# A change to a kernel

A Trainium2 kernel in Tile for eight cores. Each change is traced through the code before it is run; then its result is given, and at the end why.

## The inputs

From the reference program:

~~~python
kernel_name = 'mk_macaron_d1_jaxref_r8_1f7e15'
_drawn_inputs = setup_float32
def setup_float32(seed: int=0):
    np.random.seed(seed)
    _w = jnp.asarray
    def _L0_attn_setup():
        import jax, jax.numpy as jnp
        import numpy as np
        from math import log2, floor
        HEADS = 16
        DIM_HEAD = 64
        SCALE = DIM_HEAD ** (-0.5)
        def _get_slopes(heads):
            def pow2_slopes(n):
                start = 2 ** (-2 ** (-(log2(n) - 3)))
                return [start * start ** i for i in range(n)]
            if log2(heads).is_integer():
                return pow2_slopes(heads)
            c = 2 ** floor(log2(heads))
            return pow2_slopes(c) + pow2_slopes(2 * c)[0::2][:heads - c]
        key = jax.random.key(0)
        k1, k2, k3 = jax.random.split(key, 3)
        b, n, dim = (2, 256, 128)
        inner = HEADS * DIM_HEAD
        x = jax.random.normal(k1, (b, n, dim), dtype=jnp.float32)
        w_qkv = jax.random.normal(k2, (dim, 3 * inner), dtype=jnp.float32) * dim ** (-0.5)
        w_out = jax.random.normal(k3, (inner, dim), dtype=jnp.float32) * inner ** (-0.5)
        b_out = jnp.zeros((dim,), dtype=jnp.float32)
        return {'x': x, 'w_qkv': w_qkv, 'w_out': w_out, 'b_out': b_out}
    _L0_attn_in = _L0_attn_setup()
    def _L0_ffn_setup():
        import jax, jax.numpy as jnp
        import numpy as np
        import math
        BETA = 0.9
        THRESHOLD = 1.0
        NUM_STEPS = 5
        ALPHA = 2.0
        @jax.custom_vjp
        def spike_fn(u):
            return (u > 0).astype(u.dtype)
        def _spike_fwd(u):
            return (spike_fn(u), u)
        def _spike_bwd(u, g):
            s = jnp.pi / 2.0 * ALPHA * u
            return (g * (ALPHA / 2.0) / (1.0 + s * s),)
        spike_fn.defvjp(_spike_fwd, _spike_bwd)
        key = jax.random.key(0)
        k1, k2, k3 = jax.random.split(key, 3)
        n_embd = 128
        x = jax.random.normal(k1, (4, 256, n_embd), dtype=jnp.float32)
        W_fc = jax.random.normal(k2, (4 * n_embd, n_embd), dtype=jnp.float32) / math.sqrt(n_embd)
        W_proj = jax.random.normal(k3, (n_embd, 4 * n_embd), dtype=jnp.float32) / math.sqrt(4 * n_embd)
        return {'x': x, 'W_fc': W_fc, 'W_proj': W_proj}
    _L0_ffn_in = _L0_ffn_setup()
    _d = {'L0_attn_x': _L0_attn_in['x'], 'L0_attn_w_qkv': _L0_attn_in['w_qkv'], 'L0_attn_w_out': _L0_attn_in['w_out'], 'L0_attn_b_out': _L0_attn_in['b_out'], 'L0_ffn_W_fc': _L0_ffn_in['W_fc'], 'L0_ffn_W_proj': _L0_ffn_in['W_proj']}
    _x0 = _d['L0_attn_x']
    _d['L0_attn_x'] = jax.random.normal(jax.random.fold_in(jax.random.key(0), 1), (16, 512, 128), dtype=_x0.dtype)
    del _x0
    return _d
def setup_float32(seed=0):
    import zlib
    import numpy as np
    out = dict(_drawn_inputs(seed))
    spreads = {'L0_attn_b_out': (0.0, 0.1)}
    factors = {}
    for name, (base, spread) in spreads.items():
        noise = np.random.default_rng([zlib.crc32(name.encode()), seed]).standard_normal(out[name].shape)
        drawn = base * np.exp(spread * noise) if base else spread * noise
        out[name] = jnp.asarray(drawn.astype(out[name].dtype))
    for name, factor in factors.items():
        out[name] = (out[name] * factor).astype(out[name].dtype)
    return out
def setup_inputs():
    return {k: jnp.asarray(v).astype(jnp.bfloat16) for k, v in setup_float32(0).items()}
~~~

## The kernel

This version passes the check below.

~~~python
import math
import numpy as np
import ml_dtypes
import concourse.bass as bass
import concourse.tile as tile
from concourse import mybir
BF = mybir.dt.bfloat16
F32 = mybir.dt.float32
OP = mybir.AluOpType
ACTF = mybir.ActivationFunctionType
NCORES = 8
H = 16
LIM0 = 1.0
DH = 64
D = 128
NTOK = 512
EPS = 1e-5
VW = 66
HV = 4
def input_shard_spec():
    return {"L0_attn_x": (("core_a", "core_b", "hbm"), None, None)}
def _slopes():
    start = 2.0 ** (-(2.0 ** -(math.log2(H) - 3)))
    return [start * start**i for i in range(H)]
def _spikes(y):
    mem, cnt, reset = 0.0, 0, 0.0
    for _ in range(5):
        reset = 1.0 if mem > 1.0 else 0.0
        mem = 0.9 * mem + y - reset
        cnt += 1 if mem > 1.0 else 0
    return cnt
def _lif_thresholds():
    ts = []
    for k in range(1, 6):
        lo, hi = 0.0, 3.0
        for _ in range(80):
            mid = 0.5 * (lo + hi)
            if _spikes(mid) >= k:
                hi = mid
            else:
                lo = mid
        ts.append(hi)
    return ts
def _alibi_weights():
    sl = np.array(_slopes())
    w = np.zeros((128, 4, H))
    jl = np.arange(128)[:, None]
    for jb in range(4):
        w[:, jb, :HV] = np.exp(sl[None, :HV] * (jl - 127) + 40.0)
        w[:, jb, HV:] = np.exp(sl[None, HV:] * (jb * 128 + jl - 511) + 40.0)
    return w
def kernel(tc, ins, outs):
    nc = tc.nc
    x, wqkv, wout = ins["L0_attn_x"], ins["L0_attn_w_qkv"], ins["L0_attn_w_out"]
    bout, wfc, wproj = ins["L0_attn_b_out"], ins["L0_ffn_W_fc"], ins["L0_ffn_W_proj"]
    out = outs[0]
    thr = _lif_thresholds()
    sl = _slopes()
    aw = _alibi_weights()
    ident_d = nc.inline_tensor(np.eye(128).astype(ml_dtypes.bfloat16), name="ident_c")
    aw_d = nc.inline_tensor(aw.reshape(128, 64).astype(np.float32), name="alibi_c")
    dec = np.zeros((128, 3, HV, VW))
    for d in range(3):
        for h in range(HV):
            dec[:, d, h, :] = np.exp(-128.0 * (d + 1) * sl[h])
    dec_d = nc.inline_tensor(dec.reshape(128, -1).astype(ml_dtypes.bfloat16), name="decay_c")
    ii, jj = np.arange(NTOK)[:, None], np.arange(NTOK)[None, :]
    rel_np = np.where(jj <= ii, jj - ii, -1e30).astype(np.float32).reshape(4, 128, NTOK).transpose(1, 0, 2).reshape(128, -1)
    rel_d = nc.inline_tensor(np.ascontiguousarray(rel_np), name="rel_c")
    slp_d = nc.inline_tensor(np.tile(np.array(sl, np.float32), (128, 1)), name="slopes_c")
    pid_groups = [list(range(NCORES))]
    units = [(0, 0), (0, 1), (1, 0), (1, 1)]
    with (
        tc.sbuf_pool(name="const", bufs=1) as cp,
        tc.sbuf_pool(name="big", bufs=1) as bp,
        tc.sbuf_pool(name="work", bufs=4) as wp,
        tc.sbuf_pool(name="pp", bufs=4) as ppool,
        tc.sbuf_pool(name="safe", bufs=1) as sfp,
        tc.psum_pool(name="ps_s", bufs=2) as ps_s,
        tc.psum_pool(name="ps_m", bufs=4) as ps_m,
    ):
        xs = bp.tile([128, 2, 2, 2, D], BF, name="xs")
        ident = cp.tile([128, 128], BF, name="ident")
        wfc_s = cp.tile([128, 4, D], BF, name="wfc_s")
        wpj_s = cp.tile([128, 512], BF, name="wpj_s")
        wqkv_s = cp.tile([128, 3072], BF, name="wqkv_s")
        alibi = cp.tile([128, 4, H], F32, name="alibi")
        decay = cp.tile([128, 3, HV, VW], BF, name="decay")
        wout_s = cp.tile([128, 8, D], BF, name="wout_s")
        bias = cp.tile([128, D], BF, name="bias")
        bias10 = cp.tile([128, D], F32, name="bias10")
        mhalf = cp.tile([128, 2], F32, name="mhalf")
        nc.sync.dma_start(out=xs[:, 0], in_=x[0].rearrange("(h p k) d -> p h k d", p=128, k=2))
        nc.scalar.dma_start(out=ident[:], in_=ident_d[:, :])
        nc.scalar.dma_start(out=wfc_s[:], in_=wfc.rearrange("(k p) d -> p k d", p=128))
        nc.scalar.dma_start(out=wpj_s[:], in_=wproj[:, :])
        nc.sync.dma_start(out=alibi[:].rearrange("p a b -> p (a b)"), in_=aw_d[:, :])
        nc.sync.dma_start(out=xs[:, 1], in_=x[1].rearrange("(h p k) d -> p h k d", p=128, k=2))
        for i in range(3):
            nc.sync.dma_start(out=wqkv_s[:, i * 1024:(i + 1) * 1024], in_=wqkv[:, i * 1024:(i + 1) * 1024])
        nc.sync.dma_start(out=bias[:], in_=bout[:].unsqueeze(0).broadcast_to([128, D]))
        nc.sync.dma_start(out=decay[:].rearrange("p a b c -> p (a b c)"), in_=dec_d[:, :])
        nc.sync.dma_start(out=wout_s[:], in_=wout.rearrange("(k p) d -> p k d", p=128))
        nc.gpsimd.memset(mhalf[:], -0.5)
        rot = {"n": 0, "pools": [ps_m, ps_m, ps_s]}
        tags = {id(ps_m): "mm", id(ps_s): "S"}
        def mm_tile(shape, dt):
            pool = rot["pools"][rot["n"] % len(rot["pools"])]
            rot["n"] += 1
            return pool.tile(shape, dt, name=tags[id(pool)])
        wfcT = cp.tile([128, 4, 128], BF, name="wfcT")
        wpjT = cp.tile([128, 4, 128], BF, name="wpjT")
        def prep_w(src, dst):
            pt = mm_tile([128, 4, 128], BF)
            for k in range(4):
                sv = src[:, k] if src is wfc_s else src[:, k * 128:(k + 1) * 128]
                nc.tensor.transpose(pt[:, k], sv, ident[:])
            nc.scalar.copy(out=dst[:], in_=pt[:])
        QT = [bp.tile([128, 8, NTOK], BF, name=f"QT{b}") for b in range(2)]
        KT = [bp.tile([128, 8, NTOK], BF, name=f"KT{b}") for b in range(2)]
        VA = [bp.tile([128, 4, H, VW], BF, name=f"VA{b}") for b in range(2)]
        VX = [[bp.tile([128, 3 - jb, HV, VW], BF, name=f"VX{b}_{jb}") for jb in range(3)] for b in range(2)]
        x0 = {u: bp.tile([128, 2, D], F32, name=f"x0_{u[0]}{u[1]}") for u in units}
        x1 = {u: bp.tile([128, 2, D], F32, name=f"x1_{u[0]}{u[1]}") for u in units}
        x1b = {u: bp.tile([128, 2, D], F32, name=f"x1b_{u[0]}{u[1]}") for u in units}
        x2 = {u: bp.tile([128, 2, D], F32, name=f"x2_{u[0]}{u[1]}") for u in units}
        mine = {u: bp.tile([128, 2, D], BF, name=f"mine{u[0]}{u[1]}") for u in units}
        every = {u: bp.tile([128, 8, 2 * D], BF, name=f"every{u[0]}{u[1]}") for u in units}
        O = {u: bp.tile([128, 2, H, DH], BF, name=f"O{u[0]}{u[1]}") for u in units}
        RC = {u: bp.tile([128, 2, H, 2], F32, name=f"RC{u[0]}{u[1]}") for u in units}
        floor = cp.tile([128, 4, H], F32, name="floor")
        viol = cp.tile([128, 4, 2], F32, name="viol")
        ones = cp.tile([128, 1], F32, name="ones")
        fl_mine = cp.tile([1, 8], F32, name="fl_mine")
        fl_every = cp.tile([1, 8, 8], F32, name="fl_every")
        fl_sum = cp.tile([1, 1], F32, name="fl_sum")
        fl_int = cp.tile([1, 1], mybir.dt.int32, name="fl_int")
        nc.gpsimd.memset(ones[:], 1.0)
        def guard_setup():
            nc.gpsimd.tensor_scalar(out=floor[:], in0=alibi[:], scalar1=math.exp(-70.0), scalar2=math.exp(-58.0),
                                    op0=OP.mult, op1=OP.max)
        def guard(u):
            i = units.index(u)
            g = wp.tile([128, 2, H], F32, name="g")
            nc.vector.tensor_tensor(out=g[:], in0=RC[u][:, :, :, 0], in1=floor[:, 2 * u[1]:2 * u[1] + 2], op=OP.mult)
            nc.vector.tensor_reduce(out=viol[:, i, 0:1], in_=g[:].rearrange("p a b -> p (a b)"), axis=mybir.AxisListType.X, op=OP.max)
            nc.vector.tensor_reduce(out=viol[:, i, 1:2], in_=RC[u][:, :, :, 1], axis=mybir.AxisListType.XY, op=OP.min)
        def guard_send():
            f = cp.tile([128, 4, 2], F32, name="f")
            nc.vector.tensor_scalar(out=f[:, :, 0], in0=viol[:, :, 0], scalar1=LIM0, scalar2=None, op0=OP.is_gt)
            nc.vector.tensor_scalar(out=f[:, :, 1], in0=viol[:, :, 1], scalar1=math.exp(-20.0), scalar2=None, op0=OP.is_lt)
            fp = mm_tile([1, 8], F32)
            nc.tensor.matmul(fp[:], ones[:], f[:].rearrange("p a b -> p (a b)"), start=True, stop=True)
            nc.vector.tensor_copy(out=fl_mine[:], in_=fp[:])
            with tc.collective(replica_groups=pid_groups, shared_outs=[fl_every[:]], sems=1) as cc:
                (recv,) = cc.sems
                cc.remote_dma_broadcast_einops(fl_every[:], fl_mine[:], remote_sem=recv, repeat="R p f -> S p R f")
                cc.wait_inc(recv, 16, acquire=[fl_every[:]])
            nc.vector.tensor_reduce(out=fl_sum[:], in_=fl_every[:], axis=mybir.AxisListType.XY, op=OP.add)
            nc.vector.tensor_copy(out=fl_int[:], in_=fl_sum[:])
        def ln_T(src, eps, eng, nat):
            st = wp.tile([128, 2, 6], F32, name="st")
            mv = wp.tile([128, 2, 2], F32, name="mv")
            rs = wp.tile([128, 2], F32, name="rs")
            ve = wp.tile([128, 2], F32, name="ve")
            xn = wp.tile([128, 2, D], BF, name="xn")
            for k in range(2):
                nc.vector.bn_stats(out=st[:, k], in_=src[:, k])
            for k in range(2):
                nc.vector.bn_aggr(out=mv[:, k], in_=st[:, k])
            nc.vector.tensor_scalar(out=ve[:], in0=mv[:, :, 1], scalar1=eps, scalar2=None, op0=OP.add)
            nc.gpsimd.tensor_tensor(out=rs[:], in0=ve[:], in1=mhalf[:], op=OP.pow)
            yield
            for k in range(2):
                eng.tensor_scalar(out=xn[:, k], in0=src[:, k], scalar1=mv[:, k, 0:1], scalar2=rs[:, k:k + 1],
                                  op0=OP.subtract, op1=OP.mult)
            pt = mm_tile([128, 2, 128], BF)
            for k in range(2):
                nc.tensor.transpose(pt[:, k], xn[:, k], ident[:])
            xT = wp.tile([128, 256], BF, name="xT") if nat is None else nat
            if nat is not None:
                nc.vector.tensor_copy(out=xT[:].rearrange("d (p k) -> d k p", k=2), in_=pt[:])
            else:
                nc.vector.tensor_copy(out=xT[:], in_=pt[:].rearrange("p a b -> p (a b)"))
            yield
            return xT
        def ffn(xT, resid, dst):
            hT = wp.tile([128, 4, 256], BF, name="hT")
            for g in range(2):
                hp = mm_tile([128, 2, 256], F32)
                for k in range(2):
                    nc.tensor.matmul(hp[:, k], wfcT[:, 2 * g + k], xT[:], start=True, stop=True)
                hr = wp.tile([128, 2, 256], BF, name="hr")
                nc.scalar.activation(out=hr[:], in_=hp[:], func=ACTF.Relu)
                nc.vector.tensor_tensor(out=hT[:, 2 * g:2 * g + 2], in0=hr[:], in1=hr[:], op=OP.mult)
                yield
            yp = mm_tile([128, 2, D], F32)
            for k in range(2):
                for f in range(4):
                    nc.tensor.matmul(yp[:, k], hT[:, f, k * 128:(k + 1) * 128], wpjT[:, f], start=f == 0, stop=f == 3)
            for i, t in enumerate(thr):
                nc.vector.scalar_tensor_tensor(out=dst, in0=yp[:], scalar=t, in1=resid if i == 0 else dst,
                                               op0=OP.is_gt, op1=OP.add)
            yield
        xT2 = {u: bp.tile([128, 256], BF, name=f"xT2_{u[0]}{u[1]}") for u in units}
        def stage_pre(u, eng):
            b, half = u
            xu = xs[:, b, half]
            xT = yield from ln_T(xu, EPS, eng, None)
            nc.gpsimd.tensor_scalar(out=x0[u][:], in0=xu, scalar1=10.0, scalar2=None, op0=OP.mult)
            yield from ffn(xT, x0[u][:], x1[u][:])
            yield from ln_T(x1[u][:], 100.0 * EPS, eng, xT2[u])
            nc.gpsimd.tensor_tensor(out=x1b[u][:], in0=x1[u][:], in1=bias10[:].unsqueeze(1).broadcast_to([128, 2, D]), op=OP.add)
        def stage_v(u):
            b, half = u
            xT = xT2[u]
            for k in range(2):
                jb = 2 * half + k
                for g in range(2):
                    pv = mm_tile([128, 8, DH], F32)
                    nc.tensor.matmul(pv[:].rearrange("p a b -> p (a b)"), xT[:, k * 128:(k + 1) * 128],
                                     wqkv_s[:, 2048 + g * 512:2048 + (g + 1) * 512], start=True, stop=True)
                    nc.vector.tensor_tensor(out=VA[b][:, jb, 8 * g:8 * g + 8, 0:64], in0=pv[:],
                                            in1=alibi[:, jb, 8 * g:8 * g + 8].unsqueeze(2).broadcast_to([128, 8, DH]), op=OP.mult)
                    if g == 0:
                        for d in range(3 - jb):
                            nc.gpsimd.tensor_tensor(out=VX[b][jb][:, d], in0=VA[b][:, jb, 0:HV, :], in1=decay[:, d], op=OP.mult)
                    yield
        def qk(u, g):
            b, half = u
            t0 = half * 256
            for w0, dst in ((0, QT[b]), (1024, KT[b])):
                pq = mm_tile([128, 2, 256], F32)
                for k in range(2):
                    p = 2 * g + k
                    nc.tensor.matmul(pq[:, k], wqkv_s[:, w0 + p * 128:w0 + (p + 1) * 128], xT2[u][:], start=True, stop=True)
                nc.any.tensor_copy(out=dst[:, 2 * g:2 * g + 2, t0:t0 + 256], in_=pq[:])
        def s_pair(u, p):
            b, half = u
            if half == 0:
                groups = [[(0, 0, 0, 256), (1, 256, 128, 256)]]
            else:
                groups = [[(3, 0, 384, 512), (0, 128, 256, 512)], [(2, 0, 256, 512), (1, 256, 256, 512)]]
            res = []
            for gi, grp in enumerate(groups):
                n = sum(i1 - i0 for _, _, i0, i1 in grp)
                sp = ps_s.tile([128, 2, 512], F32, name="S")
                for jb, c, i0, i1 in grp:
                    for e in range(2):
                        nc.tensor.matmul(sp[:, e, c:c + i1 - i0], KT[b][64 * e:64 * e + 64, p, jb * 128:(jb + 1) * 128],
                                         QT[b][64 * e:64 * e + 64, p, i0:i1], start=True, stop=True)
                pt = ppool.tile([128, 2, 512], BF, name=f"P{gi}")
                nc.scalar.activation(out=pt[:, :, 0:n], in_=sp[:, :, 0:n], func=ACTF.Exp, scale=DH ** -0.5)
                diags = [0, 256] if half == 0 else [0]
                for c in diags:
                    nc.gpsimd.affine_select(out=pt[:, :, c:c + 128], in_=pt[:, :, c:c + 128], pattern=[[0, 2], [1, 128]],
                                            compare_op=OP.is_ge, fill=0.0, base=0, channel_multiplier=-1)
                res.append(pt)
            return res
        def pcol(half, jb, ib):
            if half == 0:
                return (0, {(0, 0): 0, (0, 1): 128, (1, 1): 256}[(jb, ib)])
            return {(3, 3): (0, 0), (0, 2): (0, 128), (0, 3): (0, 256), (2, 2): (1, 0), (2, 3): (1, 128),
                    (1, 2): (1, 256), (1, 3): (1, 384)}[(jb, ib)]
        def av_pair(u, p, pts):
            b, half = u
            op = ps_m.tile([128, 2, 2, VW], F32, name="mm")
            for k in range(2):
                ib = 2 * half + k
                for e in range(2):
                    h = 2 * p + e
                    for jb in range(ib + 1):
                        gi, c = pcol(half, jb, ib)
                        d = ib - jb
                        rhs = VA[b][:, jb, h] if (h >= HV or d == 0) else VX[b][jb][:, d - 1, h]
                        nc.tensor.matmul(op[:, k, e], pts[gi][:, e, c:c + 128], rhs, start=jb == 0, stop=jb == ib)
            rc = RC[u][:, :, 2 * p:2 * p + 2, :]
            nc.vector.reciprocal(out=rc, in_=op[:, :, :, 64:66])
            nc.vector.tensor_tensor(out=O[u][:, :, 2 * p:2 * p + 2], in0=op[:, :, :, 0:64],
                                    in1=rc[:, :, :, 0:1].broadcast_to([128, 2, 2, DH]), op=OP.mult)
        OTs, zps = {}, {}
        def proj(u, pairs):
            n = len(pairs)
            if pairs[0] == 0:
                OTs[u] = wp.tile([128, 8, 256], BF, name="OT")
            OT = OTs[u]
            pt = mm_tile([128, n, 2, 128], BF)
            for i, p in enumerate(pairs):
                for k in range(2):
                    nc.tensor.transpose(pt[:, i, k], O[u][:, k, 2 * p:2 * p + 2].rearrange("p a b -> p (a b)"), ident[:])
            nc.any.tensor_copy(out=OT[:, pairs[0]:pairs[0] + n], in_=pt[:].rearrange("p a b c -> p a (b c)"))
            if pairs[0] == 0:
                zps[u] = mm_tile([128, 2, D], F32)
            for p in pairs:
                for k in range(2):
                    nc.tensor.matmul(zps[u][:, k], OT[:, p].rearrange("c (t k) -> c k t", k=2)[:, k], wout_s[:, p],
                                     start=p == 0 and k == 0, stop=p == 7, skip_group_check=True)
        def stage_c(u, eng):
            zp = zps[u]
            nc.vector.scalar_tensor_tensor(out=x2[u][:], in0=zp[:], scalar=10.0, in1=x1b[u][:], op0=OP.mult, op1=OP.add)
            yield
            xT = yield from ln_T(x2[u][:], 100.0 * EPS, eng, None)
            acc = wp.tile([128, 2, D], F32, name="acc")
            yield from ffn(xT, x2[u][:], acc[:])
            nc.scalar.mul(out=mine[u][:], in_=acc[:], mul=0.1)
            b, half = u
            with tc.collective(replica_groups=pid_groups, shared_outs=[every[u][:]], sems=1) as cc:
                (recv,) = cc.sems
                cc.remote_dma_broadcast_einops(every[u][:], mine[u][:].rearrange("p k d -> p (k d)"), remote_sem=recv,
                                               repeat="R p f -> S p R f")
                cc.wait_inc(recv, 16, acquire=[every[u][:]])
            for g in range(2):
                nc.sync.dma_start(
                    out=out.rearrange("(r b) (h p k) d -> b h p r (k d)", b=2, h=2, k=2)[b, half][:, 4 * g:4 * g + 4],
                    in_=every[u][:, 4 * g:4 * g + 4])
            yield
        def drain(gen):
            for _ in gen:
                pass
        def chain(*gens):
            for g in gens:
                yield from g
        def step(gen, n):
            for _ in range(n):
                next(gen, None)
        def rr(*gens):
            live = list(gens)
            while live:
                for g in list(live):
                    if next(g, done) is done:
                        live.remove(g)
                    else:
                        yield
        done = object()
        def stage_b(u, filler, per, cuts):
            prev = None
            qk(u, 0)
            for p in range(8):
                if p % 2 == 0 and p < 6:
                    qk(u, p // 2 + 1)
                cur = s_pair(u, p)
                step(filler, per)
                if prev is not None:
                    av_pair(u, p - 1, prev)
                    for c in cuts:
                        if c[-1] == p - 1:
                            proj(u, c)
                prev = cur
            av_pair(u, 7, prev)
            drain(filler)
            proj(u, cuts[-1])
            guard(u)
        def safe_path():
            rel = sfp.tile([128, 4, NTOK], F32, name="rel")
            slp = sfp.tile([128, 8, 2], F32, name="slp")
            nc.sync.dma_start(out=rel[:].rearrange("p a b -> p (a b)"), in_=rel_d[:, :])
            nc.sync.dma_start(out=slp[:].rearrange("p a b -> p (a b)"), in_=slp_d[:, :])
            for b in range(2):
                for jb in range(4):
                    for g in range(2):
                        pv = mm_tile([128, 8, DH], F32)
                        nc.tensor.matmul(pv[:].rearrange("p a b -> p (a b)"), xT2[(b, jb // 2)][:, (jb % 2) * 128:(jb % 2 + 1) * 128],
                                         wqkv_s[:, 2048 + g * 512:2048 + (g + 1) * 512], start=True, stop=True)
                        nc.vector.tensor_copy(out=VA[b][:, jb, 8 * g:8 * g + 8, 0:64], in_=pv[:])
            for b in range(2):
                with tc.For_i(0, 8, 1) as p:
                    qs, ks = sfp.tile([128, NTOK], BF, name="qs"), sfp.tile([128, NTOK], BF, name="ks")
                    vs = sfp.tile([128, 4, 2, DH], BF, name="vs")
                    os_ = sfp.tile([128, 4, 2, DH], BF, name="os_")
                    nc.vector.tensor_copy(out=qs[:].unsqueeze(1), in_=QT[b][:, bass.ds(p, 1), :])
                    nc.vector.tensor_copy(out=ks[:].unsqueeze(1), in_=KT[b][:, bass.ds(p, 1), :])
                    for jb in range(4):
                        nc.vector.tensor_copy(out=vs[:, jb], in_=VA[b][:, jb, bass.ds(2 * p, 2), 0:64])
                    for e in range(2):
                        for ib in range(4):
                            n = (ib + 1) * 128
                            sp = ps_s.tile([128, NTOK], F32, name="S")
                            nc.tensor.matmul(sp[:, 0:n], qs[64 * e:64 * e + 64, ib * 128:(ib + 1) * 128],
                                             ks[64 * e:64 * e + 64, 0:n], start=True, stop=True)
                            s = sfp.tile([128, NTOK], F32, name="s_safe")
                            mx = sfp.tile([128, 2], F32, name="mx")
                            pe = sfp.tile([128, NTOK], BF, name="p_safe")
                            nc.vector.tensor_tensor(out=s[:, 0:n], in0=rel[:, ib, 0:n],
                                                    in1=slp[:, bass.ds(p, 1), e].broadcast_to([128, n]), op=OP.mult)
                            nc.vector.scalar_tensor_tensor(out=s[:, 0:n], in0=sp[:, 0:n], scalar=DH ** -0.5, in1=s[:, 0:n],
                                                           op0=OP.mult, op1=OP.add)
                            nc.vector.tensor_reduce(out=mx[:, 0:1], in_=s[:, 0:n], axis=mybir.AxisListType.X, op=OP.max)
                            nc.vector.tensor_scalar(out=s[:, 0:n], in0=s[:, 0:n], scalar1=mx[:, 0:1], scalar2=None, op0=OP.subtract)
                            nc.scalar.activation(out=pe[:, 0:n], in_=s[:, 0:n], func=ACTF.Exp, accum_out=mx[:, 1:2])
                            nc.vector.reciprocal(out=mx[:, 1:2], in_=mx[:, 1:2])
                            pt = ps_m.tile([128, 4, 128], BF, name="mm")
                            for jb in range(ib + 1):
                                nc.tensor.transpose(pt[:, jb], pe[:, jb * 128:(jb + 1) * 128], ident[:])
                            pts = sfp.tile([128, 4, 128], BF, name="pt_safe")
                            nc.vector.tensor_copy(out=pts[:, 0:ib + 1], in_=pt[:, 0:ib + 1])
                            op = ps_m.tile([128, DH], F32, name="mm")
                            for jb in range(ib + 1):
                                nc.tensor.matmul(op[:], pts[:, jb], vs[:, jb, e], start=jb == 0, stop=jb == ib)
                            nc.vector.tensor_scalar(out=os_[:, ib, e], in0=op[:], scalar1=mx[:, 1:2], scalar2=None, op0=OP.mult)
                    for ib in range(4):
                        nc.vector.tensor_copy(out=O[(b, ib // 2)][:, ib % 2, bass.ds(2 * p, 2), :], in_=os_[:, ib])
            for u in units:
                proj(u, (0, 1, 2, 3))
                proj(u, (4, 5, 6, 7))
                drain(stage_c(u, nc.vector))
        prep_w(wfc_s, wfcT)
        prep_w(wpj_s, wpjT)
        for b in range(2):
            nc.gpsimd.memset(VA[b][:, :, :, 65:66], 1.0)
        a0, a1 = stage_pre(units[0], nc.vector), stage_pre(units[1], nc.vector)
        step(a0, 1)
        for b in range(2):
            nc.gpsimd.tensor_copy(out=VA[b][:, :, :, 64:65], in_=alibi[:].unsqueeze(3))
        nc.gpsimd.tensor_scalar(out=bias10[:], in0=bias[:], scalar1=10.0, scalar2=None, op0=OP.mult)
        guard_setup()
        step(a0, 2)
        while next(a0, done) is not done:
            next(a1, None)
        rot["pools"] = [ps_m]
        cut2 = [(0, 1, 2, 3), (4, 5, 6, 7)]
        cut3 = [(0, 1, 2, 3), (4, 5, 6), (7,)]
        v0 = stage_v(units[0])
        stage_b(units[0], chain(v0, rr(a1), stage_v(units[1]), stage_pre(units[2], nc.gpsimd)), 3, cut2)
        stage_b(units[1], rr(stage_c(units[0], nc.vector), chain(stage_v(units[2]), stage_pre(units[3], nc.gpsimd))), 3, cut2)
        stage_b(units[2], rr(stage_c(units[1], nc.vector), stage_v(units[3])), 2, cut2)
        stage_b(units[3], stage_c(units[2], nc.vector), 2, cut3)
        rot["pools"] = [ps_m, ps_s]
        guard_send()
        drain(stage_c(units[3], nc.vector))
        bad = nc.values_load(fl_int[:])
        with tc.If(bad > 0):
            safe_path()
~~~

## The check

Each version is built for the chip and then run in the instruction-level simulator with its race detector on. The run must end, and the outputs must be finite and agree with the reference within bounds. A version can fail by a data race, a semaphore race, a deadlock, NaN or inf, wrong values, a read of memory that it has not written, or a refusal by the build. The simulator fills memory that was never written with NaN and refuses most reads of bytes that still belong to an earlier tile. Tile gives a tile its slot at its first write; tiles of one tag take their slots in the order in which the code first writes them, while other ready work may be reordered; a deadlock over slots is found when the kernel is built.

## Change 1, to the kernel above

~~~diff
--- before.py
+++ after.py
@@ -77,7 +77,8 @@
         tc.sbuf_pool(name="pp", bufs=4) as ppool,
         tc.sbuf_pool(name="safe", bufs=1) as sfp,
         tc.psum_pool(name="ps_s", bufs=2) as ps_s,
-        tc.psum_pool(name="ps_m", bufs=4) as ps_m,
+        tc.psum_pool(name="ps_o", bufs=2) as ps_o,
+        tc.psum_pool(name="ps_m", bufs=2) as ps_m,
     ):
         xs = bp.tile([128, 2, 2, 2, D], BF, name="xs")
         ident = cp.tile([128, 128], BF, name="ident")
@@ -102,8 +103,8 @@
         nc.sync.dma_start(out=decay[:].rearrange("p a b c -> p (a b c)"), in_=dec_d[:, :])
         nc.sync.dma_start(out=wout_s[:], in_=wout.rearrange("(k p) d -> p k d", p=128))
         nc.gpsimd.memset(mhalf[:], -0.5)
-        rot = {"n": 0, "pools": [ps_m, ps_m, ps_s]}
-        tags = {id(ps_m): "mm", id(ps_s): "S"}
+        rot = {"n": 0, "pools": [ps_m, ps_o, ps_s]}
+        tags = {id(ps_m): "mm", id(ps_s): "S", id(ps_o): "Op"}
         def mm_tile(shape, dt):
             pool = rot["pools"][rot["n"] % len(rot["pools"])]
             rot["n"] += 1
@@ -235,6 +236,14 @@
                     p = 2 * g + k
                     nc.tensor.matmul(pq[:, k], wqkv_s[:, w0 + p * 128:w0 + (p + 1) * 128], xT2[u][:], start=True, stop=True)
                 nc.any.tensor_copy(out=dst[:, 2 * g:2 * g + 2, t0:t0 + 256], in_=pq[:])
+            yield
+        def stage_vqk(u):
+            v = stage_v(u)
+            for g in range(4):
+                next(v, None)
+                yield
+                yield from qk(u, g)
+            yield from v
         def s_pair(u, p):
             b, half = u
             if half == 0:
@@ -264,7 +273,7 @@
                     (1, 2): (1, 256), (1, 3): (1, 384)}[(jb, ib)]
         def av_pair(u, p, pts):
             b, half = u
-            op = ps_m.tile([128, 2, 2, VW], F32, name="mm")
+            op = ps_o.tile([128, 2, 2, VW], F32, name="Op")
             for k in range(2):
                 ib = 2 * half + k
                 for e in range(2):
@@ -278,25 +287,24 @@
             nc.vector.reciprocal(out=rc, in_=op[:, :, :, 64:66])
             nc.vector.tensor_tensor(out=O[u][:, :, 2 * p:2 * p + 2], in0=op[:, :, :, 0:64],
                                     in1=rc[:, :, :, 0:1].broadcast_to([128, 2, 2, DH]), op=OP.mult)
-        OTs, zps = {}, {}
-        def proj(u, pairs):
-            n = len(pairs)
-            if pairs[0] == 0:
-                OTs[u] = wp.tile([128, 8, 256], BF, name="OT")
-            OT = OTs[u]
-            pt = mm_tile([128, n, 2, 128], BF)
-            for i, p in enumerate(pairs):
-                for k in range(2):
-                    nc.tensor.transpose(pt[:, i, k], O[u][:, k, 2 * p:2 * p + 2].rearrange("p a b -> p (a b)"), ident[:])
-            nc.any.tensor_copy(out=OT[:, pairs[0]:pairs[0] + n], in_=pt[:].rearrange("p a b c -> p a (b c)"))
-            if pairs[0] == 0:
-                zps[u] = mm_tile([128, 2, D], F32)
-            for p in pairs:
-                for k in range(2):
-                    nc.tensor.matmul(zps[u][:, k], OT[:, p].rearrange("c (t k) -> c k t", k=2)[:, k], wout_s[:, p],
-                                     start=p == 0 and k == 0, stop=p == 7, skip_group_check=True)
+        def proj(u, last=False):
+            OT = wp.tile([128, 8, 256], BF, name="OT")
+            for g in range(2):
+                pt = mm_tile([128, 4, 2, 128], BF)
+                for i in range(4):
+                    p = 4 * g + i
+                    for k in range(2):
+                        nc.tensor.transpose(pt[:, i, k], O[u][:, k, 2 * p:2 * p + 2].rearrange("p a b -> p (a b)"), ident[:])
+                nc.any.tensor_copy(out=OT[:, 4 * g:4 * g + 4], in_=pt[:].rearrange("p a b c -> p a (b c)"))
+                yield
+            zp = mm_tile([128, 2, D], F32)
+            for k in range(2):
+                for p in range(8):
+                    nc.tensor.matmul(zp[:, k], OT[:, p].rearrange("c (t k) -> c k t", k=2)[:, k], wout_s[:, p],
+                                     start=p == 0, stop=p == 7)
+            return zp
         def stage_c(u, eng):
-            zp = zps[u]
+            zp = yield from proj(u)
             nc.vector.scalar_tensor_tensor(out=x2[u][:], in0=zp[:], scalar=10.0, in1=x1b[u][:], op0=OP.mult, op1=OP.add)
             yield
             xT = yield from ln_T(x2[u][:], 100.0 * EPS, eng, None)
@@ -332,23 +340,16 @@
                     else:
                         yield
         done = object()
-        def stage_b(u, filler, per, cuts):
+        def stage_b(u, filler, per):
             prev = None
-            qk(u, 0)
             for p in range(8):
-                if p % 2 == 0 and p < 6:
-                    qk(u, p // 2 + 1)
                 cur = s_pair(u, p)
                 step(filler, per)
                 if prev is not None:
                     av_pair(u, p - 1, prev)
-                    for c in cuts:
-                        if c[-1] == p - 1:
-                            proj(u, c)
                 prev = cur
             av_pair(u, 7, prev)
             drain(filler)
-            proj(u, cuts[-1])
             guard(u)
         def safe_path():
             rel = sfp.tile([128, 4, NTOK], F32, name="rel")
@@ -400,31 +401,30 @@
                     for ib in range(4):
                         nc.vector.tensor_copy(out=O[(b, ib // 2)][:, ib % 2, bass.ds(2 * p, 2), :], in_=os_[:, ib])
             for u in units:
-                proj(u, (0, 1, 2, 3))
-                proj(u, (4, 5, 6, 7))
                 drain(stage_c(u, nc.vector))
         prep_w(wfc_s, wfcT)
         prep_w(wpj_s, wpjT)
         for b in range(2):
-            nc.gpsimd.memset(VA[b][:, :, :, 65:66], 1.0)
-        a0, a1 = stage_pre(units[0], nc.vector), stage_pre(units[1], nc.vector)
-        step(a0, 1)
+            nc.vector.memset(VA[b][:, :, :, 65:66], 1.0)
+        pre = [stage_pre(u, nc.vector) for u in units]
+        for i in range(6):
+            for j in range(4):
+                if 0 <= i - j:
+                    step(pre[j], 1)
         for b in range(2):
-            nc.gpsimd.tensor_copy(out=VA[b][:, :, :, 64:65], in_=alibi[:].unsqueeze(3))
+            nc.scalar.copy(out=VA[b][:, :, :, 64:65], in_=alibi[:].unsqueeze(3))
+        drain(pre[0])
+        step(pre[1], 1)
+        f0 = stage_vqk(units[0])
+        step(f0, 2)
+        rot["pools"] = [ps_m]
+        guard_setup()
         nc.gpsimd.tensor_scalar(out=bias10[:], in0=bias[:], scalar1=10.0, scalar2=None, op0=OP.mult)
-        guard_setup()
-        step(a0, 2)
-        while next(a0, done) is not done:
-            next(a1, None)
-        rot["pools"] = [ps_m]
-        cut2 = [(0, 1, 2, 3), (4, 5, 6, 7)]
-        cut3 = [(0, 1, 2, 3), (4, 5, 6), (7,)]
-        v0 = stage_v(units[0])
-        stage_b(units[0], chain(v0, rr(a1), stage_v(units[1]), stage_pre(units[2], nc.gpsimd)), 3, cut2)
-        stage_b(units[1], rr(stage_c(units[0], nc.vector), chain(stage_v(units[2]), stage_pre(units[3], nc.gpsimd))), 3, cut2)
-        stage_b(units[2], rr(stage_c(units[1], nc.vector), stage_v(units[3])), 2, cut2)
-        stage_b(units[3], stage_c(units[2], nc.vector), 2, cut3)
-        rot["pools"] = [ps_m, ps_s]
+        stage_b(units[0], rr(chain(f0, pre[1], stage_vqk(units[1])), chain(pre[2], pre[3])), 3)
+        stage_b(units[1], rr(chain(stage_vqk(units[2])), stage_c(units[0], nc.vector)), 3)
+        stage_b(units[2], rr(stage_vqk(units[3]), stage_c(units[1], nc.vector)), 3)
+        stage_b(units[3], stage_c(units[2], nc.vector), 2)
+        rot["pools"] = [ps_m, ps_s, ps_o]
         guard_send()
         drain(stage_c(units[3], nc.vector))
         bad = nc.values_load(fl_int[:])
~~~

### Trace

1. The hunks in order.
 - Pools: `ps_m` goes from 4 to 2 buffers; a new `ps_o` with 2, tag "Op".
 - `rot`/`tags`: small PSUM tiles rotate over "mm", "Op", "S".
 - `qk` becomes a generator; `stage_vqk` interleaves it with `stage_v` (QT, KT, VA, VX).
 - `av_pair` takes its accumulator from "Op".
 - `proj` becomes a generator returning `zp`; `stage_c` runs it.
 - `stage_b` loses its `qk` and `proj` calls and the `cuts`.
 - `safe_path` loses its two `proj` calls.
 - Main sequence: the VA memset moves to vector, the alibi column copy to scalar, four `stage_pre` generators are staggered, `drain(pre[0])` and two steps of `f0` run, and only then come `guard_setup` and the `bias10` write.

2. PSUM space. "S" is [128,2,512] F32, 4 KiB or two banks, times 2 = 4 banks. "Op" is at most one bank, times 2 = 2. "mm" is one bank, times 2 = 2. The total is 8 of 8 banks. The largest shapes through `mm_tile` are [128,2,256] F32 = 2048 B, [128,8,64] F32 = 2048 B and [128,4,2,128] BF = 2048 B; each is one bank. It fits exactly.

3. Does any generator keep an "mm" tile over a yield and starve two slots? In `ln_T`, `pt` is written and copied out in one step; `hp` and `yp` likewise. `pv` and `pq` are evacuated before their yields. In `proj`, `pt` is copied before `yield`. `zp` is filled after the last yield and returned to `stage_c`, whose next line reads it before yielding. No PSUM tile is held, so this closes.

4. SBUF work tags with 4 buffers, four `stage_pre` in flight. `xT` of each is written in step 2 and last read in step 4 by `ffn`'s second group. At most four are live. `mv` and `rs` live over one yield, and the second `ln_T` of a generator starts after its first is finished. `hT` is live from step 3 to step 5, at most three generators with a stagger of one. No cycle over slots shows.

5. Step counts of `stage_pre`. The first `ln_T` yields twice, `ffn` yields 3 times, the second `ln_T` twice: 7 yields. The code after the seventh yield is
`nc.gpsimd.tensor_tensor(out=x1b[u][:], in0=x1[u][:], in1=bias10[:]...)`, traced on the eighth `next`.
The staggered loop gives `pre[0]` a step for i = 0..5, so 6 steps; `pre[1]` gets 5, `pre[2]` 4, `pre[3]` 3.

6. Who writes `bias10` before that read? `drain(pre[0])` takes the seventh step and then the eighth, which traces the x1b add for unit (0,0). The only write of `bias10` is
`nc.gpsimd.tensor_scalar(out=bias10[:], in0=bias[:], scalar1=10.0, ...)`,
and it now stands after `drain(pre[0])`, `step(pre[1], 1)`, `step(f0, 2)` and `guard_setup()`. Could `drain` stop short of the add? It is `for _ in gen: pass`, which runs the generator to its end. Could the scheduler hoist the write? Dependencies are recorded from the traced access history; the read is traced first, so a later write is at most write-after-read and must follow it. In the old text the write stood after `step(a0, 1)`, long before the eighth `next`. The new text therefore reads a tile that nothing has yet written. This holds on every schedule, since both operations touch `bias10` and are traced in this order, so the write must follow the read.

7. The other units' reads of `bias10`. `pre[1]` has 5 + 1 = 6 steps before the write; its eighth `next` comes within `stage_b(units[0])`. `pre[2]` and `pre[3]` end there too. Only unit (0,0) is affected.

8. The moved alibi copy. `nc.scalar.copy(out=VA[b][:, :, :, 64:65], ...)` precedes `f0`, whose first step reads `VA[b][:, jb, 0:HV, :]` for VX. Columns 64 and 65 are written by then, and 0:64 just before. F32 in, BF out in SBUF is legal on scalar. It closes.

9. Does each `s_pair` of unit (0,0) find its QT and KT? `step(f0, 2)`: step 1 does V (jb 0, g 0); step 2 does `qk(u,0)`, pairs 0 and 1. In `stage_b`, three filler steps a trip alternate between f0 and the pre chain. Trip 0 gives f0 steps 3 and 4, and step 4 is `qk(u,1)`, before pair 2. `qk(u,2)` is step 6 and `qk(u,3)` step 8; f0 takes six steps in the first four trips (12 filler steps), reaching step 8 before pair 4. This closes for pairs 4 to 7.

10. V for `av_pair`. `av_pair(u, 0)` comes in trip 1 after 6 filler steps, so f0 steps 3, 4, 5: V (0,1), `qk 1`, V (1,0). Heads 0 and 1 need jb 0 and 1 with g 0, both present. Pair 4 needs V (1,1), step 7, the ninth filler step, done by the end of trip 2. Later units have their `stage_vqk` drained in the previous `stage_b`, and keys of half 0 remain.

11. `proj` accumulation. With k outside, `start=p == 0` for k = 1 clears the bank's bits only after k = 0 is finished. By the Trainium skill on PSUM the clearing spares data, so the k = 0 sums stay. `stage_c(units[0])` starts in `stage_b(units[1])`, after all eight `av_pair` of unit 0. In `safe_path`, `stage_c` now includes `proj`, so the deleted calls are replaced.

12. `guard_setup` writes `floor` before the first `guard(units[0])` at the end of `stage_b(units[0])`. `fp` in `guard_send` may fall in `ps_m`, `ps_s` or `ps_o`; each is legal.

13. Weighing. Everything checked closes except step 6: the x1b add of unit (0,0) reads `bias10` before its first write, since `drain(pre[0])` runs past the seventh yield. It is certain. A tile gets its slot at its first write, so the read finds neither slot nor data; a read of unwritten memory is the natural report. A slot dependency failure at build, or the NaN fill passing into x1b, are lesser alternatives. The forecast is failure as a read of never-written memory.

Verdict before the run: it reads memory that it has not written, or goes out of bounds (chance of passing: 3 in 100).

### Result

The version read memory that it had not written, or went out of bounds.

~~~text
concourse.bass_interp.WorkerFailure: Worker process crashed during simulation: 1 (exit code 1), 2 (exit code 1), 3 (exit code 1), 4 (exit code 1), 5 (exit code 1), 6 (exit code 1), 7 (exit code 1), 8 (exit code 1)
Worker 1 raised RuntimeError: Attempt to read data for sbuf tensor bias10_127 (id: 15) accessed memory that's uninitialized
(The other workers' errors are in this exception's `raised`, and on stderr.)
~~~

## Trying a fix

Step 6 of the trace found this fault. Worker 1's message names `bias10_127` (id: 15) as uninitialized: the x1b add of unit (0, 0), traced inside `drain(pre[0])`, precedes the tile's only write. That write has to stand before the drain.

~~~diff
--- before.py
+++ after.py
@@ -414,4 +414,5 @@
         for b in range(2):
             nc.scalar.copy(out=VA[b][:, :, :, 64:65], in_=alibi[:].unsqueeze(3))
+        nc.gpsimd.tensor_scalar(out=bias10[:], in0=bias[:], scalar1=10.0, scalar2=None, op0=OP.mult)
         drain(pre[0])
         step(pre[1], 1)
@@ -420,5 +421,4 @@
         rot["pools"] = [ps_m]
         guard_setup()
-        nc.gpsimd.tensor_scalar(out=bias10[:], in0=bias[:], scalar1=10.0, scalar2=None, op0=OP.mult)
         stage_b(units[0], rr(chain(f0, pre[1], stage_vqk(units[1])), chain(pre[2], pre[3])), 3)
         stage_b(units[1], rr(chain(stage_vqk(units[2])), stage_c(units[0], nc.vector)), 3)
~~~

The staggered loop gives `pre[0]` only six steps, so its eighth, the x1b add, now follows the `bias10` write. The DMA into `bias` is traced far earlier. No tile or PSUM bank is added; the eight banks stay full. The crash could have hidden wrong values or a race in `stage_vqk`, `proj` or the collectives, but the counts for QT, KT, VA and VX close, so passing is likely. Chance of passing: 90 in 100.

The patched version passed the check.

The run confirms that tracing the write ahead of the drain is enough and that the crash hid no second fault; the patched version was not run on a chip. The patch cures the fault. It gives up only the new place of the `bias10` line behind `guard_setup()`; the pools, the generators and the stagger stay. Directly before the staggered loop would serve as well.

## Why change 1 failed

Two rules decide it: Tile records dependencies in the traced order, so a later write can only be held behind an earlier read, and the simulator refuses most reads of never-written bytes, as the message shows for this one. The passing kernel was protected because the write stood after `step(a0, 1)`, seven resumptions before the add.

A chip would be harmed likewise (not run): both instructions are on the gpsimd queue with the read first, so `x1b` of `units[0]` would take leftover SBUF bytes.

The trace in hindsight. The forecast was right. Step 6 decided it, resting on the count in step 5. Recounted, the filler steps of steps 9 and 10 also hold: f0 reaches step 5 after 6 filler steps, step 7 at the ninth and step 8 within 12. One clause of step 13 is not borne out: it says the read finds no slot, but the message reports a read of an SBUF tensor that lacked only data. The result settles the alternatives of step 13: the build produced a program and the simulator stopped on the unwritten read, so neither a slot failure at build nor NaN came first. The message names no instruction, but the `units[0]` add is the only read of `bias10` traced before its write; the other three are traced after it and must wait for it.

To carry over. When a setup write is moved past calls that advance or drain generators, count each generator's yields against the steps it has been given, including the code behind its last yield, and check that no read that needs the written value is traced before the moved write.
